# A change to a kernel

A Trainium2 kernel in raw Bass. Each change is traced through the code before it is run; then its result is given, and at the end why.

## The inputs

The reference program's inputs, by name, type and shape:

~~~text
x: float32 [16, 128, 128]
ctx_1024: float32 [16, 77, 128]
mask_1x1xSxS_ik0: int32 [1, 1, 128, 128]
L0_xattn_sa_qw: float32 [128, 128]
L0_xattn_sa_qb: float32 [128]
L0_xattn_sa_kw: float32 [128, 128]
L0_xattn_sa_kb: float32 [128]
L0_xattn_sa_vw: float32 [128, 128]
L0_xattn_sa_vb: float32 [128]
L0_xattn_sa_ow: float32 [128, 128]
L0_xattn_sa_ob: float32 [128]
L0_xattn_ca_qw: float32 [128, 128]
L0_xattn_ca_qb: float32 [128]
L0_xattn_ca_kw: float32 [128, 128]
L0_xattn_ca_kb: float32 [128]
L0_xattn_ca_vw: float32 [128, 128]
L0_xattn_ca_vb: float32 [128]
L0_xattn_ca_ow: float32 [128, 128]
L0_xattn_ca_ob: float32 [128]
L0_xattn_w1: float32 [128, 512]
L0_xattn_b1: float32 [512]
L0_xattn_w2: float32 [512, 128]
L0_xattn_b2: float32 [128]
L0_xattn_g1: float32 [128]
L0_xattn_be1: float32 [128]
L0_xattn_g2: float32 [128]
L0_xattn_be2: float32 [128]
L0_xattn_g3: float32 [128]
L0_xattn_be3: float32 [128]
L1_xattn_gamma: float32 [128]
L1_xattn_beta: float32 [128]
~~~

## The kernel

This version passes the check below. Parts that the changes do not touch are left out, as marked.

~~~python
from contextlib import ExitStack
import concourse.bass as bass
from concourse import mybir
F32 = mybir.dt.float32
BF16 = mybir.dt.bfloat16
I32 = mybir.dt.int32
ALU = mybir.AluOpType
ACT = mybir.ActivationFunctionType
AX_X = mybir.AxisListType.X
AX_XY = mybir.AxisListType.XY
P = 128
NH = 16
HD = 8
UNITS = 4
RH = 4
RG = 2
HR = 32
HALVES = 2
RP = P // RG
G = 2
MASKED = -float(2 ** 48)
LN_EPS = 1e-5
DEN_EPS = 1e-6
VW = 32
C_SQB, C_SKB, C_CQB, C_CKB, C_B1, C_G1, C_E1, C_G2, C_E2, C_G3, C_E3 = 0, 1, 2, 3, 4, 8, 9, 10, 11, 12, 13
C_SVB, C_CVB = 14, 15
N_COLS = 16
R_SOB, R_COB, R_B2, R_G1, R_E1, R_G2, R_E2, R_G3, R_E3, R_GAM, R_BET = range(11)
N_ROWS = 11
W_SQ, W_SK, W_SV, W_CK, W_SO, W_CO, W_CQ, W_CV, W_1, W_2 = 0, 1, 2, 3, 4, 5, 6, 7, 8, 12
N_W = 16
def decoder_layer_kernel(nc, x, x_t, ctx_n, ctx_t, mask_q, mask_k, weights, cols, rows, ident, out):
    B, S, D = x.shape
    SK = ctx_n.shape[1]
    NG = B // G
    NF = 4
    SCALE = 1.0 / float(HD) ** 0.5
    KLEN = {"s": S, "c": SK}
    CT = 4
    K_COPIES = {"s": 2, "c": 3}
    NEXT, SELF, CROSS, TAIL, LAST = -1, 0, 1, 2, 3
    FINAL = NG - 1 + TAIL
    def static(i):
        return isinstance(i, int)
    def on(i, first):
        return 0 <= i - first < NG if static(i) else True
    def begun(i, first):
        return min(max(i - first, 0), NG) if static(i) else i - first
# ... lines 49 to 52 left out
    JOB_STAGES = [SELF, SELF, CROSS, CROSS]
    def job_index(i, k):
        return count(i, JOB_STAGES, k)
# ... lines 56 to 66 left out
    PROJ_USES = [
# ... lines 68 to 71 left out
    USE_NAMES = [name for name, *_ in PROJ_USES]
    def bank_of(name):
        return USE_NAMES.index(name) % 2
    def use_index(i, name):
        bank = bank_of(name)
        return count(i, [stage for _, stage, *_ in PROJ_USES[bank::2]], USE_NAMES[bank::2].index(name))
    def uses_at(i, k, u):
        return [name for name, stage, *at in PROJ_USES if tuple(at) == (k, u) and on(i, stage)]
    def wait_reuse(eng, sem, value):
        if not static(value) or value > 0:
            eng.wait_ge(sem, value)
    def run_iterations(iteration):
        for i in range(NEXT, NG + LAST):
            iteration(i)
    with ExitStack() as ctx:
        def sb(name, shape, dt=F32):
            return ctx.enter_context(nc.sbuf_tensor(name, shape, dt))
        def psum(name, shape, dt=F32):
            return ctx.enter_context(nc.psum_tensor(name, shape, dt))
        def sem(name):
            return ctx.enter_context(nc.semaphore(name))
        w_sb = sb("w_sb", [P, N_W, P])
        col_sb = sb("col_sb", [P, N_COLS])
        row_sb = sb("row_sb", [P, N_ROWS, P])
        id_f = sb("id_f", [P, P])
# ... lines 97 to 102 left out
        bias_k = sb("bias_k", [P, RG, S], BF16)
        neg_half = sb("neg_half", [P, G])
        warm = sb("warm", [P, G])
        zeros_b = sb("zeros_b", [P, P], BF16)
        res_bias = sb("res_bias", [P, 2, P])
        vb_wide = sb("vb_wide", [P, 2, P])
        out_bias = sb("out_bias", [P, 2, P])
# ... lines 110 to 113 left out
        r3 = sb("r3", [P, B, D])
        o_all = sb("o_all", [P, B, D])
# ... lines 116 to 146 left out
        x3 = sb("x3", [P, G, D])
        st6_f = sb("st6_f", [P, G, 6])
        mv_f = sb("mv_f", [P, G, 2])
        var_f = sb("var_f", [P, G])
        rstd_f = sb("rstd_f", [P, G])
        y3 = sb("y3", [P, G, D])
        y3_g = sb("y3_g", [P, G, D])
        x3_t = sb("x3_t", [P, G, S])
        e_q = sb("e_q", [P, G, S])
        phi_q = sb("phi_q", [P, G, S])
        e_k = sb("e_k", [SK, G, D])
        phi_k = sb("phi_k", [SK, G, D])
        kv_sb = sb("kv_sb", [P, G, D + 1])
        den = sb("den", [P, G])
        rec4 = sb("rec4", [P, G])
        x4 = sb("x4", [P, G, D])
        st6_l = sb("st6_l", [P, G, 6])
        mv_l = sb("mv_l", [P, G, 2])
        var_l = sb("var_l", [P, G])
        rstd_l = sb("rstd_l", [P, G])
        y4 = sb("y4", [P, G, D])
        y4_g = sb("y4_g", [P, G, D])
        s1_ps = [psum(f"s1_ps{n}", [P, RH * S]) for n in range(2)]
        s2_ps = [psum(f"s2_ps{n}", [P, RH * S]) for n in range(2)]
        av_ps = psum("av_ps", [P, 2 * S])
        post_ps = psum("post_ps", [P, 4, S])
        proj_ps = [psum(f"proj_ps{n}", [P, RH * S]) for n in range(2)]
        names = """w_first w_second w_rest cols_in rows_in ident_in mask_in x_loaded0 x_loaded1 xt_loaded0 xt_loaded1 ct_loaded0 ct_loaded1 ct_loaded2 ct_loaded3 cn_loaded
# ... lines 175 to 180 left out
            hi_sqk hi_cq hi_ck spread_sq spread_sk spread_cq spread_ck
            st3_ready mv3_ready var3_ready rstd3_ready y3_ready y3g_ready r3_ready
            relq_ready expq_ready phiq_ready relk_ready expk_ready phik_ready
            up_early relu_early down_early x3_early st3_early
            den_ready rec4_ready st4_ready mv4_ready var4_ready rstd4_ready y4_ready y4g_ready out_ready"""
        M = {n: sem(n) for n in names.split()}
        def first_b(i):
            return 1 if i == FINAL else 0
        up_early_ps = [s2_ps[n][:, 0:2 * S].rearrange("p (c n) -> p c n", c=2) for n in range(2)]
        down_early_ps = s1_ps[1][:, 0:D]
        nmt_ps = s1_ps[1][:, 0:S // 2].bitcast(BF16)
        def wait_full(eng, i, name):
            eng.wait_ge(M[f"proj_full{bank_of(name)}"], use_index(i, name) + 1)
        def wait_read(eng, i, name):
            eng.wait_ge(M[f"proj_read{bank_of(name)}"], use_index(i, name) + 1)
        def full(name):
            return M[f"proj_full{bank_of(name)}"]
        def read(name):
            return M[f"proj_read{bank_of(name)}"]
# ... lines 200 to 224 left out
        def _(sp):
            def load_xt(g):
                sp.dma_start(xt_in[:, g % 2, :, :], x_t[bass.ds(g, 1)].rearrange("a p b n -> (a p) b n")).then_inc(
                    M[f"xt_loaded{g % 2}"], 16)
            def spread_q(i, name, kind, g):
                wait_read(sp, i, name)
                s2_done(sp, kind, g - 2)
                spread_q_rows(sp, kind, g, (2, 3) if hi_on_scalar(kind, g) else range(4))
# ... lines 233 to 235 left out
            def load_cn(g):
# ... lines 237 to 240 left out
                sp.dma_start(cn_in[:, :, 0:D], ctx_n[bass.ds(g * G, G)].rearrange("b k d -> k b d")).then_inc(
                    M["cn_loaded"], 16)
            def settle():
                sp.nop(nofuse=True)
            load_xt(0)
            sp.dma_start(w_sb[:, 0:2, :], weights[:, 0:2, :]).then_inc(M["w_first"], 16)
            sp.dma_start(mask_q_i[:], mask_q).then_inc(M["mask_in"], 16)
            sp.dma_start(w_sb[:, 2:6, :], weights[:, 2:6, :]).then_inc(M["w_second"], 16)
# ... lines 249 to 252 left out
            def late_loads():
                load_xt(1)
                load_ct(1)
                sp.dma_start(row_sb[:], rows.unsqueeze(0).to_broadcast([P, N_ROWS, P])).then_inc(M["rows_in"], 16)
                load_x(0)
                sp.dma_start(w_sb[:, 6:N_W, :], weights[:, 6:N_W, :]).then_inc(M["w_rest"], 16)
            def iteration(i):
# ... lines 260 to 276 left out
                        late_loads()
                if on(i, LAST):
                    g = i - LAST
                    sp.wait_ge(M["out_ready"], g + 1)
                    settle()
                    sp.dma_start(out[bass.ds(g * G, G)].rearrange("b p d -> p b d"),
                                 o_all[:, bass.ds(g * G, G), :]).then_inc(M["stored"], 16)
                if on(i, NEXT):
                    wait_read(sp, i, "svck")
                    spread_k(sp, "c", i - NEXT)
                if on(i + 1, TAIL):
                    load_cn(i + 1 - TAIL)
                if on(i, SELF):
                    spread_q(i, "cq", "c", i - SELF)
            run_iterations(iteration)
            sp.wait_ge(M["stored"], 16 * NG)
        @block.tensor
        def _(pe):
            def keep_busy(n, bank=s2_ps[0]):
                for _ in range(n):
                    nc.tensor.matmul(bank[:, :], zeros_b[:], zeros_b[:].unsqueeze(1).to_broadcast([P, RH, S]),
                                     start=True, stop=True, skip_group_check=True)
# ... lines 299 to 327 left out
            def transpose_max(job):
                pe.wait_ge(M["nm_ready"], job + 1)
                wait_reuse(pe, M["maxt_ready"], job)
                nc.tensor.transpose(nmt_ps, nm_parts[:], id_b[:]).then_inc(M["nmt_ready"], 1)
# ... lines 332 to 380 left out
            def open_bank(i, name):
                wait_reuse(pe, read(name), use_index(i, name))
                return proj_ps[bank_of(name)]
# ... lines 384 to 441 left out
            def transpose_y3(i):
                pe.wait_ge(M["y3_ready"], i - TAIL + 1)
                bank = open_bank(i, "yt")
                for b in range(G):
                    last = nc.tensor.transpose(bank[:, b * S:(b + 1) * S], y3[:, b, :], id_f[:])
                last.then_inc(full("yt"), 1)
            def linear_attention(i):
                pe.wait_ge(M["phiq_ready"], i - TAIL + 1)
                bank = open_bank(i, "la")
                for b in range(G):
                    last = nc.tensor.matmul(bank[:, b * (D + 1):(b + 1) * (D + 1)], phi_q[:, b, :], kv_sb[:, b, :],
                                            start=True, stop=True)
                last.then_inc(full("la"), 1)
            TAIL_BLANKS = {(0, "y"): 3, (0, "pv"): 2, (0, "end"): 1,
                           (1, "scores"): 1, (1, "y"): 3, (1, "pv"): 1, (1, "end"): 2,
                           (3, "y"): 2, (3, "pv"): 2, (3, "att"): 1, (3, "proj"): 2, (3, "end"): 2,
                           (4, "scores"): 2, (4, "y"): 2, (4, "pv"): 2, (4, "proj"): 1,
                           (5, "scores"): 1, (5, "y"): 1, (5, "end"): 3,
                           (6, "scores"): 2, (6, "y"): 4, (6, "pv"): 2, (6, "end"): 2,
                           (7, "scores"): 5}
            def blanks(i, k, at):
                slot = 4 * (i - NG) + k
                if (slot, at) in TAIL_BLANKS:
                    keep_busy(TAIL_BLANKS[slot, at], (s2_ps if slot < 2 else s1_ps)[0])
            def light_work(i, k, u):
                prev_y = schedule(i, k)[3]
                for name in uses_at(i, k, u):
                    if name[0] == "y" and name != "yt":
                        transpose_y(i, name, prev_y[3])
                    elif name == "cv":
                        project_v(open_bank(i, "cv"), W_CV, ct_in[:, (i - CROSS) % CT, :, :], SK).then_inc(full("cv"), 1)
                    elif name == "svck":
                        g = i - NEXT
                        if static(i) and i == NEXT:
                            pe.wait_ge(M["w_second"], 16)
                        pe.wait_ge(M[f"ct_loaded{g % CT}"], 16 * (g // CT + 1))
                        bank = open_bank(i, "svck")
                        project_v(bank, W_SV, xt_in[:, g % 2, :, :], S)
                        project_t(bank, W_CK, ct_in[:, g % CT, :, :], G * S, G * SK).then_inc(full("svck"), 1)
                        if static(i) and i == NEXT:
                            fold_value_bias()
                    elif name == "sqk":
                        pe.wait_ge(M[f"xt_loaded{(i - NEXT) % 2}"], 16 * ((i - NEXT) // 2 + 1))
                        project_qk(i, "sqk", W_SQ, W_SK, xt_in[:, (i - NEXT) % 2, :, :], S)
                    elif name == "cq":
                        wait_read(pe, i, "ys0")
                        wait_read(pe, i, "ys1")
                        project_t(open_bank(i, "cq"), W_CQ, x1_t[:], 0, G * S).then_inc(full("cq"), 1)
                    elif name == "h01":
                        wait_read(pe, i, "yc0")
                        wait_read(pe, i, "yc1")
                        mlp_up(i, "h01", 0)
                    elif name == "h23":
                        mlp_up(i, "h23", 2)
                    elif name == "ff":
                        mlp_down(i)
                    elif name == "kv":
                        context_kv(i)
                    elif name == "yt":
                        transpose_y3(i)
                    elif name == "la":
                        linear_attention(i)
            def iteration(i):
                for k in range(4):
# ... lines 506 to 549 left out
                        transpose_max(nxt[3])
                    light_work(i, k, 3)
                    light_work(i, k, 4)
                    blanks(i, k, "end")
            run_iterations(iteration)
        @block.scalar
        def _(act):
            act.dma_start(id_f[:], ident).then_inc(M["ident_in"], 16)
# ... lines 558 to 562 left out
            def col(c):
                return col_sb[:, c:c + 1]
# ... lines 565 to 617 left out
            def relu_early(i, n):
# ... lines 619 to 621 left out
                for h in range(2):
                    last = nc.scalar.activation(hid[:, 2 * n + h, 0, :], up_early_ps[n][:, h, :], ACT.Relu,
                                                bias=col(C_B1 + 2 * n + h))
                last.then_inc(M["relu_early"], 1)
            def light_work(i, k, u):
                if (k, u) == (0, 4) and on(i, TAIL):
                    act.wait_ge(M["cn_loaded"], 16 * (i - TAIL + 1))
                    wait_reuse(act, M["phik_ready"], i - TAIL)
                    nc.scalar.activation(e_k[:], cn_in[:, :, 0:D], ACT.Relu, scale=-1.0).then_inc(M["relk_ready"], 1)
                    act.wait_ge(M["relk_ready"], i - TAIL + 1)
                    nc.scalar.activation(e_k[:], e_k[:], ACT.Exp, scale=-1.0).then_inc(M["expk_ready"], 1)
                for name in uses_at(i, k, u):
                    bank = proj_ps[bank_of(name)]
                    if name[0] == "y" and name != "yt":
                        scale_y(i, name)
                    elif name == "sqk":
                        wait_full(act, i, "sqk")
                        split_hi(i, "sqk", i - NEXT, "sq", 0, C_SQB)
                        split_hi(i, "sqk", i - NEXT, "sk", G * S, C_SKB).then_inc(M["hi_sqk"], 1)
                        if i == NEXT:
                            wait_read(act, i, "sqk")
                            spread_k(act, "s", 0)
                    elif name == "cv":
                        store_v(i, "cv", "c").then_inc(read("cv"), 1)
                    elif name == "svck":
                        store_v(i, "svck", "s")
                        split_hi(i, "svck", i - NEXT, "ck", G * S, C_CKB).then_inc(M["hi_ck"], 1)
                    elif name == "cq":
                        wait_full(act, i, "cq")
                        split_hi(i, "cq", i - SELF, "cq", 0, C_CQB).then_inc(M["hi_cq"], 1)
                        if hi_on_scalar("c", i - SELF):
                            act.wait_ge(M["hi_cq"], i - SELF + 1)
                            s2_done(act, "c", i - SELF - 2)
                            spread_q_rows(act, "c", i - SELF, (0, 1))
                    elif name == "h01":
                        relu(i, name, 0)
                    elif name == "h23":
                        relu(i, name, 2)
                    elif name == "kv":
                        wait_full(act, i, "kv")
                        if not static(i) or i > TAIL:
                            wait_full(act, i - 1, "la")
                        nc.scalar.copy(kv_sb[:], bank[:, 0:G * (D + 1)].rearrange("p (b n) -> p b n", b=G)).then_inc(
                            read("kv"), 1)
                    elif name == "yt":
                        wait_full(act, i, "yt")
                        wait_reuse(act, M["phiq_ready"], i - TAIL)
                        nc.scalar.activation(x3_t[:], bank[:, 0:G * S].rearrange("p (b n) -> p b n", b=G),
                                             ACT.Identity, bias=col(C_E3), scale=col(C_G3)).then_inc(read("yt"), 1)
                        wait_read(act, i, "yt")
                        nc.scalar.activation(e_q[:], x3_t[:], ACT.Relu, scale=-1.0).then_inc(M["relq_ready"], 1)
                        act.wait_ge(M["relq_ready"], i - TAIL + 1)
                        nc.scalar.activation(e_q[:], e_q[:], ACT.Exp, scale=-1.0).then_inc(M["expq_ready"], 1)
# ... lines 675 to 699 left out
        def _(dve):
# ... lines 701 to 716 left out
            dve.wait_ge(M["cols_in"], 16)
            nc.vector.tensor_copy(vb_wide[:], col_sb[:, C_SVB:C_SVB + 2].unsqueeze(2).to_broadcast([P, 2, P])).then_inc(
                M["vb_ready"], 1)
            dve.wait_ge(M["mask_in"], 32)
            nc.vector.tensor_scalar(bias_k[:], mask_k_i[:], 0.0, MASKED, ALU.is_equal, ALU.mult)
            nc.vector.tensor_scalar(bias_q[:], mask_q_i[:], 0.0, MASKED, ALU.is_equal, ALU.mult).then_inc(
                M["bias_set"], 1)
            def col(c):
                return col_sb[:, c:c + 1]
# ... lines 726 to 775 left out
            def split_lo(i, name, key, at, c):
                n = lo[key].shape[2]
                return nc.vector.scalar_tensor_tensor(
                    lo[key][:], proj_ps[bank_of(name)][:, at:at + G * n].rearrange("p (b n) -> p b n", b=G),
                    col(c), hi[key][:], ALU.add, ALU.subtract)
            def norm_stats(src, st, mom, names, g, b0=0):
                s_st, s_mv = names
                for b in range(b0, G):
                    last = nc.vector.bn_stats(st[:, b, :], src[:, b, :])
                last.then_inc(M[s_st], 1)
                dve.wait_ge(M[s_st], g + 1)
                dve.nop(nofuse=True)
                for b in range(b0, G):
                    last = nc.vector.bn_aggr(mom[:, b, :], st[:, b, :])
                last.then_inc(M[s_mv], 1)
# ... lines 791 to 794 left out
                    last = nc.vector.tensor_tensor(out_bias[:, n, :], av_ps[:, n * P:(n + 1) * P], row_sb[:, r, :],
                                                   ALU.add)
                last.then_inc(M["fold_read"], 1)
            def finish_last(g):
                dve.wait_ge(M["rstd4_ready"], g + 1)
                for b in range(G):
                    last = nc.vector.tensor_scalar(y4[:, b, :], x4[:, b, :], mv_l[:, b, 0:1], rstd_l[:, b:b + 1],
                                                   ALU.subtract, ALU.mult)
                last.then_inc(M["y4_ready"], 1)
                dve.wait_ge(M["y4_ready"], g + 1)
                nc.vector.tensor_tensor(y4_g[:], y4[:], row_sb[:, R_GAM:R_GAM + 1, :].to_broadcast([P, G, P]),
                                        ALU.mult).then_inc(M["y4g_ready"], 1)
                dve.wait_ge(M["y4g_ready"], g + 1)
                nc.vector.tensor_tensor(o_all[:, bass.ds(g * G, G), :], y4_g[:],
                                        row_sb[:, R_BET:R_BET + 1, :].to_broadcast([P, G, P]), ALU.add).then_inc(
                    M["out_ready"], 1)
            def early_residual(i):
                dve.wait_ge(M["down_early"], 1)
                dve.wait_ge(M["res_ready"], job_index(i, 0) - 1)
                nc.vector.tensor_tensor(x3[:, 0:1, :], down_early_ps.unsqueeze(1), r2[:, bass.ds((i - TAIL) * G, 1), :],
                                        ALU.add).then_inc(M["x3_early"], 1)
                dve.wait_ge(M["x3_early"], 1)
                nc.vector.bn_stats(st6_f[:, 0, :], x3[:, 0, :]).then_inc(M["st3_early"], 1)
                dve.wait_ge(M["st3_early"], 1)
                dve.nop(nofuse=True)
                nc.vector.bn_aggr(mv_f[:, 0, :], st6_f[:, 0, :])
            def light_work(i, k, u):
                g = i - TAIL
                if (i, k, u) == (FINAL, 1, 0):
                    early_residual(i)
                if (k, u) == (0, 0) and on(i, LAST):
                    wait_read(dve, i - 1, "la")
                    norm_stats(x4, st6_l, mv_l, ("st4_ready", "mv4_ready"), i - LAST)
                    if i - LAST == NG - 1:
                        finish_last(i - LAST)
                if (k, u) == (0, 4) and on(i, NEXT):
                    dve.wait_ge(M["hi_sqk"], i - NEXT + 1)
                    split_lo(i, "sqk", "sq", 0, C_SQB)
                    split_lo(i, "sqk", "sk", G * S, C_SKB).then_inc(read("sqk"), 1)
                if (k, u) == (1, 1) and on(i, TAIL):
                    dve.wait_ge(M["expk_ready"], g + 1)
                    nc.vector.scalar_tensor_tensor(phi_k[:], e_k[:], 1.0, cn_in[:, :, 0:D], ALU.subtract,
                                                   ALU.max).then_inc(M["phik_ready"], 1)
                if (k, u) == (2, -1) and on(i, TAIL):
                    wait_full(dve, i, "ff")
                    dve.wait_ge(M["res_ready"], job_index(i, 0))
                    b0 = first_b(i)
                    nc.vector.tensor_tensor(x3[:, b0:G, :],
                                            proj_ps[bank_of("ff")][:, b0 * D:G * D].rearrange("p (b d) -> p b d", d=D),
                                            r2[:, bass.ds(g * G + b0, G - b0), :], ALU.add).then_inc(read("ff"), 1)
                if (k, u) == (2, 1) and on(i, TAIL):
                    wait_read(dve, i, "ff")
                    norm_stats(x3, st6_f, mv_f, ("st3_ready", "mv3_ready"), g, first_b(i))
                if (k, u) == (2, 2) and on(i, TAIL):
                    dve.wait_ge(M["rstd3_ready"], g + 1)
                    wait_reuse(dve, M["y3g_ready"], g)
                    for b in range(G):
                        last = nc.vector.tensor_scalar(y3[:, b, :], x3[:, b, :], mv_f[:, b, 0:1], rstd_f[:, b:b + 1],
                                                       ALU.subtract, ALU.mult)
                    last.then_inc(M["y3_ready"], 1)
                if (k, u) == (2, 4) and on(i, NEXT):
                    dve.wait_ge(M["hi_ck"], i - NEXT + 1)
                    split_lo(i, "svck", "ck", G * S, C_CKB).then_inc(read("svck"), 1)
                if (k, u) == (3, 1) and on(i, TAIL):
                    dve.wait_ge(M["expq_ready"], g + 1)
                    nc.vector.scalar_tensor_tensor(phi_q[:], e_q[:], 1.0, x3_t[:], ALU.subtract, ALU.max).then_inc(
                        M["phiq_ready"], 1)
                if (k, u) == (3, 3) and on(i, SELF):
                    dve.wait_ge(M["hi_cq"], i - SELF + 1)
                    split_lo(i, "cq", "cq", 0, C_CQB).then_inc(read("cq"), 1)
                if (k, u) == (3, 4) and on(i, TAIL):
                    wait_full(dve, i, "la")
                    la = proj_ps[bank_of("la")][:, 0:G * (D + 1)].rearrange("p (b n) -> p b n", b=G)
                    nc.vector.tensor_scalar(den[:], la[:, :, D], DEN_EPS, None, ALU.add).then_inc(M["den_ready"], 1)
                    dve.wait_ge(M["den_ready"], g + 1)
                    nc.vector.reciprocal(rec4[:], den[:]).then_inc(M["rec4_ready"], 1)
                    dve.wait_ge(M["rec4_ready"], g + 1)
                    dve.wait_ge(M["r3_ready"], g + 1)
                    wait_reuse(dve, M["y4_ready"], g)
                    for b in range(G):
                        last = nc.vector.scalar_tensor_tensor(x4[:, b, :].unsqueeze(1), la[:, b:b + 1, 0:D],
                                                              rec4[:, b:b + 1], r3[:, bass.ds(g * G + b, 1), :],
                                                              ALU.mult, ALU.add)
                    last.then_inc(read("la"), 1)
# ... lines 879 to 911 left out
        def _(pool):
# ... lines 913 to 916 left out
            def row(r, n):
                return row_sb[:, r:r + 1, :].to_broadcast([P, n, P])
# ... lines 919 to 923 left out
            def first_residual(g):
                pool.wait_ge(M[f"x_loaded{g % 2}"], 16 * (g // 2 + 1))
                nc.gpsimd.tensor_tensor(r0[:, bass.ds(g * G, G), :], x_all[:, bass.ds(g * G, G), :],
                                        out_bias[:, 0:1, :].to_broadcast([P, G, P]), ALU.add).then_inc(M["r0_ready"], 1)
            def inverse_root(kind, b, g, job):
                pool.wait_ge(M["mv_ready"], job + 1)
                nc.gpsimd.tensor_scalar(var_e[:, b, :], mv[:, b, 1:2], LN_EPS, None, ALU.add).then_inc(M["var_ready"], 1)
                pool.wait_ge(M["var_ready"], job + 1)
                nc.gpsimd.tensor_tensor(rstd[:, b, :], var_e[:, b, :], neg_half[:, 0:1], ALU.pow).then_inc(
                    M["rstd_ready"], 1)
            def next_residual(kind, b, g, job):
                gain, n, res = (R_G1, 0, r1) if kind == "s" else (R_G2, 1, r2)
                pool.wait_ge(M["yn_ready"], job + 1)
                nc.gpsimd.tensor_tensor(y_g[:], y_n[:, b, :], row_sb[:, gain, :], ALU.mult).then_inc(M["yg_ready"], 1)
                pool.wait_ge(M["yg_ready"], job + 1)
                nc.gpsimd.tensor_tensor(res[:, bass.ds(g * G + b, 1), :], y_g[:].unsqueeze(1),
                                        res_bias[:, n:n + 1, :], ALU.add).then_inc(M["res_ready"], 1)
            def last_norm(g):
                pool.wait_ge(M["mv4_ready"], g + 1)
                nc.gpsimd.tensor_scalar(var_l[:], mv_l[:, :, 1], LN_EPS, None, ALU.add).then_inc(M["var4_ready"], 1)
                pool.wait_ge(M["var4_ready"], g + 1)
                nc.gpsimd.tensor_tensor(rstd_l[:], var_l[:], neg_half[:], ALU.pow).then_inc(M["rstd4_ready"], 1)
                if g == NG - 1:
                    return
                pool.wait_ge(M["rstd4_ready"], g + 1)
                for b in range(G):
                    last = nc.gpsimd.tensor_scalar(y4[:, b, :], x4[:, b, :], mv_l[:, b, 0:1], rstd_l[:, b:b + 1],
                                                   ALU.subtract, ALU.mult)
                last.then_inc(M["y4_ready"], 1)
                pool.wait_ge(M["y4_ready"], g + 1)
                nc.gpsimd.tensor_tensor(y4_g[:], y4[:], row(R_GAM, G), ALU.mult).then_inc(M["y4g_ready"], 1)
                pool.wait_ge(M["y4g_ready"], g + 1)
                nc.gpsimd.tensor_tensor(o_all[:, bass.ds(g * G, G), :], y4_g[:], row(R_BET, G), ALU.add).then_inc(
                    M["out_ready"], 1)
            def iteration(i):
                g = i - TAIL
                for k in range(4):
                    cur, nxt, prev, prev_y = schedule(i, k)
                    if k == 0 and on(i, SELF):
                        first_residual(i - SELF)
                    if k == 2 and on(i, TAIL):
                        pool.wait_ge(M["mv3_ready"], g + 1)
                        nc.gpsimd.tensor_scalar(var_f[:], mv_f[:, :, 1], LN_EPS, None, ALU.add).then_inc(
                            M["var3_ready"], 1)
                        pool.wait_ge(M["var3_ready"], g + 1)
                        nc.gpsimd.tensor_tensor(rstd_f[:], var_f[:], neg_half[:], ALU.pow).then_inc(
                            M["rstd3_ready"], 1)
                    if prev:
                        inverse_root(*prev)
                    if prev and i == FINAL:
                        next_residual(*prev)
                    if k == 0 and on(i, LAST):
                        last_norm(i - LAST)
                    if prev and i != FINAL:
                        next_residual(*prev)
                    if k == 2 and on(i, TAIL):
                        pool.wait_ge(M["y3_ready"], g + 1)
                        nc.gpsimd.tensor_tensor(y3_g[:], y3[:], row(R_G3, G), ALU.mult).then_inc(M["y3g_ready"], 1)
                        pool.wait_ge(M["y3g_ready"], g + 1)
                        nc.gpsimd.tensor_tensor(r3[:, bass.ds(g * G, G), :], y3_g[:], row(R_E3, G), ALU.add).then_inc(
                            M["r3_ready"], 1)
            run_iterations(iteration)
def kernel(**inputs):
    import numpy as np
# ... lines 988 to 1020 left out
    args = [nc.dram_tensor("in_" + n, v.shape, mybir.dt.from_np(v.dtype), kind="ExternalInput").ap()
            for n, v in data.items()]
    out = nc.dram_tensor("out", (b, s, d), F32, kind="ExternalOutput").ap()
# ... lines 1024 to 1027 left out
~~~

## The check

Each version is built for the chip and then run in the instruction-level simulator with its race detector on. The run must end, and the outputs must be finite and agree with the reference within bounds. A version can fail by a data race, a semaphore race, a deadlock, NaN or inf, wrong values, a read of memory that it has not written, or a refusal by the build. The simulator fills memory that was never written with NaN and refuses most reads of bytes that still belong to an earlier tile.

## Change 1, to the kernel above

~~~diff
--- before.py
+++ after.py
@@ -103,6 +103,7 @@
         bias_k = sb("bias_k", [P, RG, S], BF16)
         neg_half = sb("neg_half", [P, G])
         warm = sb("warm", [P, G])
+        neg_third = sb("neg_third", [P, 2])
         zeros_b = sb("zeros_b", [P, P], BF16)
         res_bias = sb("res_bias", [P, 2, P])
         vb_wide = sb("vb_wide", [P, 2, P])
@@ -181,13 +182,17 @@
             hi_sqk hi_cq hi_ck spread_sq spread_sk spread_cq spread_ck
             st3_ready mv3_ready var3_ready rstd3_ready y3_ready y3g_ready r3_ready
             relq_ready expq_ready phiq_ready relk_ready expk_ready phik_ready
-            up_early relu_early down_early x3_early st3_early
+            up_early relu_early down_early x3_early st3_early mv3_early var3_early rstd3_early y3_early y3g_early r3_early
+            yt_early relq_early expq_early x3t_early phiq_early kv_early la_early den_early rec4_early x4_early
+            st4_early mv4_early var4_early rstd4_early y4_early y4g_early out_early neg_set x3t_ready
             den_ready rec4_ready st4_ready mv4_ready var4_ready rstd4_ready y4_ready y4g_ready out_ready"""
         M = {n: sem(n) for n in names.split()}
         def first_b(i):
             return 1 if i == FINAL else 0
         up_early_ps = [s2_ps[n][:, 0:2 * S].rearrange("p (c n) -> p c n", c=2) for n in range(2)]
         down_early_ps = s1_ps[1][:, 0:D]
+        yt_early_ps = s2_ps[0][:, 0:S]
+        la_early_ps = s2_ps[1][:, 0:D + 1]
         nmt_ps = s1_ps[1][:, 0:S // 2].bitcast(BF16)
         def wait_full(eng, i, name):
             eng.wait_ge(M[f"proj_full{bank_of(name)}"], use_index(i, name) + 1)
@@ -242,6 +247,9 @@
                     M["cn_loaded"], 16)
             def settle():
                 sp.nop(nofuse=True)
+            def store(b0, n):
+                sp.dma_start(out[bass.ds(b0, n)].rearrange("b p d -> p b d"),
+                             o_all[:, bass.ds(b0, n), :]).then_inc(M["stored"], 16)
             load_xt(0)
             sp.dma_start(w_sb[:, 0:2, :], weights[:, 0:2, :]).then_inc(M["w_first"], 16)
             sp.dma_start(mask_q_i[:], mask_q).then_inc(M["mask_in"], 16)
@@ -277,10 +285,13 @@
                         late_loads()
                 if on(i, LAST):
                     g = i - LAST
+                    if g == NG - 1:
+                        sp.wait_ge(M["out_early"], 1)
+                        settle()
+                        store(g * G, 1)
                     sp.wait_ge(M["out_ready"], g + 1)
                     settle()
-                    sp.dma_start(out[bass.ds(g * G, G)].rearrange("b p d -> p b d"),
-                                 o_all[:, bass.ds(g * G, G), :]).then_inc(M["stored"], 16)
+                    store(g * G + first_b(i - 1), G - first_b(i - 1))
                 if on(i, NEXT):
                     wait_read(sp, i, "svck")
                     spread_k(sp, "c", i - NEXT)
@@ -289,7 +300,7 @@
                 if on(i, SELF):
                     spread_q(i, "cq", "c", i - SELF)
             run_iterations(iteration)
-            sp.wait_ge(M["stored"], 16 * NG)
+            sp.wait_ge(M["stored"], 16 * (NG + 1))
         @block.tensor
         def _(pe):
             def keep_busy(n, bank=s2_ps[0]):
@@ -442,23 +453,31 @@
             def transpose_y3(i):
                 pe.wait_ge(M["y3_ready"], i - TAIL + 1)
                 bank = open_bank(i, "yt")
-                for b in range(G):
+                for b in range(first_b(i), G):
                     last = nc.tensor.transpose(bank[:, b * S:(b + 1) * S], y3[:, b, :], id_f[:])
                 last.then_inc(full("yt"), 1)
             def linear_attention(i):
                 pe.wait_ge(M["phiq_ready"], i - TAIL + 1)
                 bank = open_bank(i, "la")
-                for b in range(G):
+                for b in range(first_b(i), G):
                     last = nc.tensor.matmul(bank[:, b * (D + 1):(b + 1) * (D + 1)], phi_q[:, b, :], kv_sb[:, b, :],
                                             start=True, stop=True)
                 last.then_inc(full("la"), 1)
+            def transpose_y3_early():
+                pe.wait_ge(M["y3_early"], 1)
+                nc.tensor.transpose(yt_early_ps, y3[:, 0, :], id_f[:]).then_inc(M["yt_early"], 1)
+            def linear_attention_early(i):
+                wait_read(pe, i, "kv")
+                pe.wait_ge(M["phiq_early"], 1)
+                nc.tensor.matmul(la_early_ps, phi_q[:, 0, :], kv_sb[:, 0, :], start=True, stop=True,
+                                 skip_group_check=True).then_inc(M["la_early"], 1)
             TAIL_BLANKS = {(0, "y"): 3, (0, "pv"): 2, (0, "end"): 1,
                            (1, "scores"): 1, (1, "y"): 3, (1, "pv"): 1, (1, "end"): 2,
                            (3, "y"): 2, (3, "pv"): 2, (3, "att"): 1, (3, "proj"): 2, (3, "end"): 2,
                            (4, "scores"): 2, (4, "y"): 2, (4, "pv"): 2, (4, "proj"): 1,
-                           (5, "scores"): 1, (5, "y"): 1, (5, "end"): 3,
-                           (6, "scores"): 2, (6, "y"): 4, (6, "pv"): 2, (6, "end"): 2,
-                           (7, "scores"): 5}
+                           (5, "scores"): 1, (5, "y"): 1, (5, "end"): 1,
+                           (6, "proj"): 5, (6, "end"): 1,
+                           (7, "scores"): 2}
             def blanks(i, k, at):
                 slot = 4 * (i - NG) + k
                 if (slot, at) in TAIL_BLANKS:
@@ -550,7 +569,11 @@
                         transpose_max(nxt[3])
                     light_work(i, k, 3)
                     light_work(i, k, 4)
+                    if (i, k) == (FINAL, 1):
+                        transpose_y3_early()
                     blanks(i, k, "end")
+                    if (i, k) == (FINAL, 2):
+                        linear_attention_early(i)
             run_iterations(iteration)
         @block.scalar
         def _(act):
@@ -623,7 +646,17 @@
                     last = nc.scalar.activation(hid[:, 2 * n + h, 0, :], up_early_ps[n][:, h, :], ACT.Relu,
                                                 bias=col(C_B1 + 2 * n + h))
                 last.then_inc(M["relu_early"], 1)
+            def query_exp_early():
+                act.wait_ge(M["yt_early"], 1)
+                act.wait_ge(M["neg_set"], 1)
+                nc.scalar.activation(e_q[:, 0, :], yt_early_ps, ACT.Relu, bias=neg_third[:, 1:2],
+                                     scale=neg_third[:, 0:1]).then_inc(M["relq_early"], 1)
+                act.wait_ge(M["relq_early"], 1)
+                nc.scalar.activation(e_q[:, 0, :], e_q[:, 0, :], ACT.Exp, scale=-1.0).then_inc(M["expq_early"], 1)
             def light_work(i, k, u):
+                if (i, k, u) == (FINAL, 2, 0):
+                    act.wait_ge(M["phiq_ready"], i - TAIL)
+                    query_exp_early()
                 if (k, u) == (0, 4) and on(i, TAIL):
                     act.wait_ge(M["cn_loaded"], 16 * (i - TAIL + 1))
                     wait_reuse(act, M["phik_ready"], i - TAIL)
@@ -666,6 +699,14 @@
                     elif name == "yt":
                         wait_full(act, i, "yt")
                         wait_reuse(act, M["phiq_ready"], i - TAIL)
+                        if i == FINAL:
+                            act.wait_ge(M["neg_set"], 1)
+                            nc.scalar.activation(e_q[:, 1, :], bank[:, S:2 * S], ACT.Relu, bias=neg_third[:, 1:2],
+                                                 scale=neg_third[:, 0:1]).then_inc(M["relq_ready"], 1)
+                            act.wait_ge(M["relq_ready"], i - TAIL + 1)
+                            nc.scalar.activation(e_q[:, 1, :], e_q[:, 1, :], ACT.Exp, scale=-1.0).then_inc(
+                                M["expq_ready"], 1)
+                            continue
                         nc.scalar.activation(x3_t[:], bank[:, 0:G * S].rearrange("p (b n) -> p b n", b=G),
                                              ACT.Identity, bias=col(C_E3), scale=col(C_G3)).then_inc(read("yt"), 1)
                         wait_read(act, i, "yt")
@@ -717,6 +758,8 @@
             dve.wait_ge(M["cols_in"], 16)
             nc.vector.tensor_copy(vb_wide[:], col_sb[:, C_SVB:C_SVB + 2].unsqueeze(2).to_broadcast([P, 2, P])).then_inc(
                 M["vb_ready"], 1)
+            nc.vector.tensor_scalar(neg_third[:], col_sb[:, C_G3:C_G3 + 2], -1.0, None, ALU.mult).then_inc(
+                M["neg_set"], 1)
             dve.wait_ge(M["mask_in"], 32)
             nc.vector.tensor_scalar(bias_k[:], mask_k_i[:], 0.0, MASKED, ALU.is_equal, ALU.mult)
             nc.vector.tensor_scalar(bias_q[:], mask_q_i[:], 0.0, MASKED, ALU.is_equal, ALU.mult).then_inc(
@@ -795,19 +838,16 @@
                     last = nc.vector.tensor_tensor(out_bias[:, n, :], av_ps[:, n * P:(n + 1) * P], row_sb[:, r, :],
                                                    ALU.add)
                 last.then_inc(M["fold_read"], 1)
-            def finish_last(g):
-                dve.wait_ge(M["rstd4_ready"], g + 1)
-                for b in range(G):
-                    last = nc.vector.tensor_scalar(y4[:, b, :], x4[:, b, :], mv_l[:, b, 0:1], rstd_l[:, b:b + 1],
-                                                   ALU.subtract, ALU.mult)
-                last.then_inc(M["y4_ready"], 1)
-                dve.wait_ge(M["y4_ready"], g + 1)
-                nc.vector.tensor_tensor(y4_g[:], y4[:], row_sb[:, R_GAM:R_GAM + 1, :].to_broadcast([P, G, P]),
-                                        ALU.mult).then_inc(M["y4g_ready"], 1)
-                dve.wait_ge(M["y4g_ready"], g + 1)
-                nc.vector.tensor_tensor(o_all[:, bass.ds(g * G, G), :], y4_g[:],
-                                        row_sb[:, R_BET:R_BET + 1, :].to_broadcast([P, G, P]), ALU.add).then_inc(
-                    M["out_ready"], 1)
+            def finish_last(g, b, rstd_ready, y_ready, yg_ready, done):
+                dve.wait_ge(*rstd_ready)
+                nc.vector.tensor_scalar(y4[:, b, :], x4[:, b, :], mv_l[:, b, 0:1], rstd_l[:, b:b + 1],
+                                        ALU.subtract, ALU.mult).then_inc(y_ready[0], 1)
+                dve.wait_ge(*y_ready)
+                nc.vector.tensor_tensor(y4_g[:, b, :], y4[:, b, :], row_sb[:, R_GAM, :], ALU.mult).then_inc(
+                    yg_ready[0], 1)
+                dve.wait_ge(*yg_ready)
+                nc.vector.tensor_tensor(o_all[:, bass.ds(g * G + b, 1), :], y4_g[:, b:b + 1, :],
+                                        row_sb[:, R_BET:R_BET + 1, :], ALU.add).then_inc(done, 1)
             def early_residual(i):
                 dve.wait_ge(M["down_early"], 1)
                 dve.wait_ge(M["res_ready"], job_index(i, 0) - 1)
@@ -817,16 +857,47 @@
                 nc.vector.bn_stats(st6_f[:, 0, :], x3[:, 0, :]).then_inc(M["st3_early"], 1)
                 dve.wait_ge(M["st3_early"], 1)
                 dve.nop(nofuse=True)
-                nc.vector.bn_aggr(mv_f[:, 0, :], st6_f[:, 0, :])
+                nc.vector.bn_aggr(mv_f[:, 0, :], st6_f[:, 0, :]).then_inc(M["mv3_early"], 1)
+            def standardise_early(i):
+                dve.wait_ge(M["rstd3_early"], 1)
+                wait_reuse(dve, M["y3g_ready"], i - TAIL)
+                nc.vector.tensor_scalar(y3[:, 0, :], x3[:, 0, :], mv_f[:, 0, 0:1], rstd_f[:, 0:1], ALU.subtract,
+                                        ALU.mult).then_inc(M["y3_early"], 1)
+            def third_t(src, b):
+                return nc.vector.tensor_scalar(x3_t[:, b, :], src, col(C_G3), col(C_E3), ALU.mult, ALU.add)
+            def query_map(b):
+                return nc.vector.scalar_tensor_tensor(phi_q[:, b, :], e_q[:, b, :], 1.0, x3_t[:, b, :], ALU.subtract,
+                                                      ALU.max)
+            def divide_early(i):
+                dve.wait_ge(M["la_early"], 1)
+                nc.vector.tensor_scalar(den[:, 0:1], la_early_ps[:, D:D + 1], DEN_EPS, None, ALU.add).then_inc(
+                    M["den_early"], 1)
+                dve.wait_ge(M["den_early"], 1)
+                nc.vector.reciprocal(rec4[:, 0:1], den[:, 0:1]).then_inc(M["rec4_early"], 1)
+                dve.wait_ge(M["rec4_early"], 1)
+                dve.wait_ge(M["r3_early"], 1)
+                wait_reuse(dve, M["y4_ready"], i - TAIL)
+                nc.vector.scalar_tensor_tensor(x4[:, 0:1, :], la_early_ps[:, 0:D].unsqueeze(1), rec4[:, 0:1],
+                                               r3[:, bass.ds((i - TAIL) * G, 1), :], ALU.mult, ALU.add).then_inc(
+                    M["x4_early"], 1)
+            def last_stats_early():
+                dve.wait_ge(M["x4_early"], 1)
+                nc.vector.bn_stats(st6_l[:, 0, :], x4[:, 0, :]).then_inc(M["st4_early"], 1)
+                dve.wait_ge(M["st4_early"], 1)
+                dve.nop(nofuse=True)
+                nc.vector.bn_aggr(mv_l[:, 0, :], st6_l[:, 0, :]).then_inc(M["mv4_early"], 1)
             def light_work(i, k, u):
                 g = i - TAIL
                 if (i, k, u) == (FINAL, 1, 0):
                     early_residual(i)
                 if (k, u) == (0, 0) and on(i, LAST):
                     wait_read(dve, i - 1, "la")
-                    norm_stats(x4, st6_l, mv_l, ("st4_ready", "mv4_ready"), i - LAST)
+                    norm_stats(x4, st6_l, mv_l, ("st4_ready", "mv4_ready"), i - LAST, first_b(i - 1))
                     if i - LAST == NG - 1:
-                        finish_last(i - LAST)
+                        finish_last(NG - 1, 0, (M["rstd4_early"], 1), (M["y4_early"], 1), (M["y4g_early"], 1),
+                                    M["out_early"])
+                        finish_last(NG - 1, 1, (M["rstd4_ready"], NG), (M["y4_ready"], NG), (M["y4g_ready"], NG),
+                                    M["out_ready"])
                 if (k, u) == (0, 4) and on(i, NEXT):
                     dve.wait_ge(M["hi_sqk"], i - NEXT + 1)
                     split_lo(i, "sqk", "sq", 0, C_SQB)
@@ -835,6 +906,8 @@
                     dve.wait_ge(M["expk_ready"], g + 1)
                     nc.vector.scalar_tensor_tensor(phi_k[:], e_k[:], 1.0, cn_in[:, :, 0:D], ALU.subtract,
                                                    ALU.max).then_inc(M["phik_ready"], 1)
+                if (i, k, u) == (FINAL, 1, 4):
+                    standardise_early(i)
                 if (k, u) == (2, -1) and on(i, TAIL):
                     wait_full(dve, i, "ff")
                     dve.wait_ge(M["res_ready"], job_index(i, 0))
@@ -845,17 +918,32 @@
                 if (k, u) == (2, 1) and on(i, TAIL):
                     wait_read(dve, i, "ff")
                     norm_stats(x3, st6_f, mv_f, ("st3_ready", "mv3_ready"), g, first_b(i))
+                if (i, k, u) == (FINAL, 2, 2):
+                    wait_reuse(dve, M["phiq_ready"], g)
+                    dve.wait_ge(M["yt_early"], 1)
+                    third_t(yt_early_ps, 0).then_inc(M["x3t_early"], 1)
+                    dve.wait_ge(M["x3t_early"], 1)
+                    dve.wait_ge(M["expq_early"], 1)
+                    query_map(0).then_inc(M["phiq_early"], 1)
                 if (k, u) == (2, 2) and on(i, TAIL):
                     dve.wait_ge(M["rstd3_ready"], g + 1)
                     wait_reuse(dve, M["y3g_ready"], g)
-                    for b in range(G):
+                    for b in range(first_b(i), G):
                         last = nc.vector.tensor_scalar(y3[:, b, :], x3[:, b, :], mv_f[:, b, 0:1], rstd_f[:, b:b + 1],
                                                        ALU.subtract, ALU.mult)
                     last.then_inc(M["y3_ready"], 1)
                 if (k, u) == (2, 4) and on(i, NEXT):
                     dve.wait_ge(M["hi_ck"], i - NEXT + 1)
                     split_lo(i, "svck", "ck", G * S, C_CKB).then_inc(read("svck"), 1)
-                if (k, u) == (3, 1) and on(i, TAIL):
+                if (i, k, u) == (FINAL, 3, 1):
+                    wait_full(dve, i, "yt")
+                    third_t(proj_ps[bank_of("yt")][:, S:2 * S], 1).then_inc(M["x3t_ready"], 1)
+                    divide_early(i)
+                    dve.wait_ge(M["x3t_ready"], 1)
+                    dve.wait_ge(M["expq_ready"], g + 1)
+                    query_map(1).then_inc(M["phiq_ready"], 1)
+                    last_stats_early()
+                elif (k, u) == (3, 1) and on(i, TAIL):
                     dve.wait_ge(M["expq_ready"], g + 1)
                     nc.vector.scalar_tensor_tensor(phi_q[:], e_q[:], 1.0, x3_t[:], ALU.subtract, ALU.max).then_inc(
                         M["phiq_ready"], 1)
@@ -865,13 +953,15 @@
                 if (k, u) == (3, 4) and on(i, TAIL):
                     wait_full(dve, i, "la")
                     la = proj_ps[bank_of("la")][:, 0:G * (D + 1)].rearrange("p (b n) -> p b n", b=G)
-                    nc.vector.tensor_scalar(den[:], la[:, :, D], DEN_EPS, None, ALU.add).then_inc(M["den_ready"], 1)
+                    b0 = first_b(i)
+                    nc.vector.tensor_scalar(den[:, b0:G], la[:, b0:G, D], DEN_EPS, None, ALU.add).then_inc(
+                        M["den_ready"], 1)
                     dve.wait_ge(M["den_ready"], g + 1)
-                    nc.vector.reciprocal(rec4[:], den[:]).then_inc(M["rec4_ready"], 1)
+                    nc.vector.reciprocal(rec4[:, b0:G], den[:, b0:G]).then_inc(M["rec4_ready"], 1)
                     dve.wait_ge(M["rec4_ready"], g + 1)
                     dve.wait_ge(M["r3_ready"], g + 1)
                     wait_reuse(dve, M["y4_ready"], g)
-                    for b in range(G):
+                    for b in range(b0, G):
                         last = nc.vector.scalar_tensor_tensor(x4[:, b, :].unsqueeze(1), la[:, b:b + 1, 0:D],
                                                               rec4[:, b:b + 1], r3[:, bass.ds(g * G + b, 1), :],
                                                               ALU.mult, ALU.add)
@@ -938,13 +1028,14 @@
                 pool.wait_ge(M["yg_ready"], job + 1)
                 nc.gpsimd.tensor_tensor(res[:, bass.ds(g * G + b, 1), :], y_g[:].unsqueeze(1),
                                         res_bias[:, n:n + 1, :], ALU.add).then_inc(M["res_ready"], 1)
-            def last_norm(g):
+            def last_root(g, b0=0):
                 pool.wait_ge(M["mv4_ready"], g + 1)
-                nc.gpsimd.tensor_scalar(var_l[:], mv_l[:, :, 1], LN_EPS, None, ALU.add).then_inc(M["var4_ready"], 1)
+                nc.gpsimd.tensor_scalar(var_l[:, b0:G], mv_l[:, b0:G, 1], LN_EPS, None, ALU.add).then_inc(
+                    M["var4_ready"], 1)
                 pool.wait_ge(M["var4_ready"], g + 1)
-                nc.gpsimd.tensor_tensor(rstd_l[:], var_l[:], neg_half[:], ALU.pow).then_inc(M["rstd4_ready"], 1)
-                if g == NG - 1:
-                    return
+                nc.gpsimd.tensor_tensor(rstd_l[:, b0:G], var_l[:, b0:G], neg_half[:, b0:G], ALU.pow).then_inc(
+                    M["rstd4_ready"], 1)
+            def last_scaled(g):
                 pool.wait_ge(M["rstd4_ready"], g + 1)
                 for b in range(G):
                     last = nc.gpsimd.tensor_scalar(y4[:, b, :], x4[:, b, :], mv_l[:, b, 0:1], rstd_l[:, b:b + 1],
@@ -952,9 +1043,30 @@
                 last.then_inc(M["y4_ready"], 1)
                 pool.wait_ge(M["y4_ready"], g + 1)
                 nc.gpsimd.tensor_tensor(y4_g[:], y4[:], row(R_GAM, G), ALU.mult).then_inc(M["y4g_ready"], 1)
+            def last_shifted(g):
                 pool.wait_ge(M["y4g_ready"], g + 1)
                 nc.gpsimd.tensor_tensor(o_all[:, bass.ds(g * G, G), :], y4_g[:], row(R_BET, G), ALU.add).then_inc(
                     M["out_ready"], 1)
+            def first_roots_early(i):
+                pool.wait_ge(M["mv3_early"], 1)
+                nc.gpsimd.tensor_scalar(var_f[:, 0:1], mv_f[:, 0:1, 1], LN_EPS, None, ALU.add).then_inc(
+                    M["var3_early"], 1)
+                pool.wait_ge(M["var3_early"], 1)
+                nc.gpsimd.tensor_tensor(rstd_f[:, 0:1], var_f[:, 0:1], neg_half[:, 0:1], ALU.pow).then_inc(
+                    M["rstd3_early"], 1)
+                pool.wait_ge(M["y3_early"], 1)
+                nc.gpsimd.tensor_tensor(y3_g[:, 0, :], y3[:, 0, :], row_sb[:, R_G3, :], ALU.mult).then_inc(
+                    M["y3g_early"], 1)
+                pool.wait_ge(M["y3g_early"], 1)
+                nc.gpsimd.tensor_tensor(r3[:, bass.ds((i - TAIL) * G, 1), :], y3_g[:, 0:1, :],
+                                        row_sb[:, R_E3:R_E3 + 1, :], ALU.add).then_inc(M["r3_early"], 1)
+            def last_root_early():
+                pool.wait_ge(M["mv4_early"], 1)
+                nc.gpsimd.tensor_scalar(var_l[:, 0:1], mv_l[:, 0:1, 1], LN_EPS, None, ALU.add).then_inc(
+                    M["var4_early"], 1)
+                pool.wait_ge(M["var4_early"], 1)
+                nc.gpsimd.tensor_tensor(rstd_l[:, 0:1], var_l[:, 0:1], neg_half[:, 0:1], ALU.pow).then_inc(
+                    M["rstd4_early"], 1)
             def iteration(i):
                 g = i - TAIL
                 for k in range(4):
@@ -963,25 +1075,38 @@
                         first_residual(i - SELF)
                     if k == 2 and on(i, TAIL):
                         pool.wait_ge(M["mv3_ready"], g + 1)
-                        nc.gpsimd.tensor_scalar(var_f[:], mv_f[:, :, 1], LN_EPS, None, ALU.add).then_inc(
+                        b0 = first_b(i)
+                        nc.gpsimd.tensor_scalar(var_f[:, b0:G], mv_f[:, b0:G, 1], LN_EPS, None, ALU.add).then_inc(
                             M["var3_ready"], 1)
                         pool.wait_ge(M["var3_ready"], g + 1)
-                        nc.gpsimd.tensor_tensor(rstd_f[:], var_f[:], neg_half[:], ALU.pow).then_inc(
+                        nc.gpsimd.tensor_tensor(rstd_f[:, b0:G], var_f[:, b0:G], neg_half[:, b0:G], ALU.pow).then_inc(
                             M["rstd3_ready"], 1)
+                    if (i, k) == (FINAL, 0):
+                        last_root(i - LAST)
+                        last_scaled(i - LAST)
                     if prev:
                         inverse_root(*prev)
                     if prev and i == FINAL:
                         next_residual(*prev)
-                    if k == 0 and on(i, LAST):
-                        last_norm(i - LAST)
+                    if (i, k) == (FINAL, 0):
+                        first_roots_early(i)
+                        last_shifted(i - LAST)
+                    elif k == 0 and i == FINAL + 1:
+                        last_root_early()
+                        last_root(i - LAST, 1)
+                    elif k == 0 and on(i, LAST):
+                        last_root(i - LAST)
+                        last_scaled(i - LAST)
+                        last_shifted(i - LAST)
                     if prev and i != FINAL:
                         next_residual(*prev)
                     if k == 2 and on(i, TAIL):
                         pool.wait_ge(M["y3_ready"], g + 1)
-                        nc.gpsimd.tensor_tensor(y3_g[:], y3[:], row(R_G3, G), ALU.mult).then_inc(M["y3g_ready"], 1)
+                        nc.gpsimd.tensor_tensor(y3_g[:, b0:G, :], y3[:, b0:G, :], row(R_G3, G - b0),
+                                                ALU.mult).then_inc(M["y3g_ready"], 1)
                         pool.wait_ge(M["y3g_ready"], g + 1)
-                        nc.gpsimd.tensor_tensor(r3[:, bass.ds(g * G, G), :], y3_g[:], row(R_E3, G), ALU.add).then_inc(
-                            M["r3_ready"], 1)
+                        nc.gpsimd.tensor_tensor(r3[:, bass.ds(g * G + b0, G - b0), :], y3_g[:, b0:G, :],
+                                                row(R_E3, G - b0), ALU.add).then_inc(M["r3_ready"], 1)
             run_iterations(iteration)
 def kernel(**inputs):
     import numpy as np
~~~

### Trace

1. The hunks in order.
- SBUF gains `neg_third` [P, 2].
- 26 new semaphore names are added. `yt_early_ps` is `s2_ps[0][:, 0:S]`, and `la_early_ps` is `s2_ps[1][:, 0:D + 1]`.
- SP gets `store(b0, n)`. The last group is stored in two halves, and the final wait becomes `16 * (NG + 1)`.
- PE: `yt` and `la` skip b=0 at FINAL. Early versions run at the end of k=1 and k=2. The blanks change.
- ACT: `query_exp_early` runs at (FINAL, 2, 0). The FINAL `yt` branch writes only `e_q[:, 1, :]` and continues.
- DVE: `neg_third` is written. `standardise_early`, `third_t`, `query_map`, `divide_early` and `last_stats_early` are added. `finish_last` is done per b.
- Pool: `last_norm` is split in three, `first_roots_early` and `last_root_early` are added, and the group operations start at b0.

2. Operands. `neg_third` copies columns 12 and 13 (`C_G3`, `C_E3`), times -1, after `cols_in`. ACT computes relu(-g*y - e), which is relu(-x3), and then exp of its negative, matching the old formula. `third_t` computes g*y + e on DVE. Both ACT uses wait on `neg_set`. Pool's new operands are all SBUF. `la_early_ps` is 129 fp32, which is 516 bytes in one bank. The SBUF growth is 8 bytes of data per partition. The semaphore total cannot be formed because names are left out; the Trainium skill gives 256 per core.

3. Does Pool block itself at FINAL, k=0? Its order is `last_root(NG-2)`, `last_scaled`, `inverse_root(prev)`, `next_residual(prev)`, `first_roots_early`, `last_shifted`. `mv4_ready` >= NG-1 is met by DVE at (0, 0) of FINAL. The last cross job appears to be the one at k=3 of iteration NG, hence `prev` at FINAL k=0, although `schedule` is left out. Its residual is therefore issued before `first_roots_early`. `mv3_early` comes from DVE (1, 0), and `y3_early` from DVE (1, 4), which needs `rstd3_early` and `y3g_ready` >= NG-1 from the previous iteration. No printed DVE line before (1, 4) waits for something later on Pool. The chain runs forward.

4. Is `y3[:, 0, :]` overwritten while PE still transposes the previous group? DVE waited for `down_early` in `early_residual`. PE issues that after the previous iteration's `yt`, and matmuls complete in program order by the Trainium skill's TensorE page. The Pool reader is closed by `wait_reuse(dve, M["y3g_ready"], i - TAIL)`.

5. `s2_ps[0]` and `s2_ps[1]`: who used them last? The early MLP halves did, read by ACT with `relu_early`, and `down_early` consumes `hid`. DVE's wait on `down_early` leads to `y3_early` and so to `transpose_y3_early`. That orders ACT's reads before the new write, subject to the hidden `down_early` waiting on both halves. The blanks in slots 4 to 7 use `s1_ps[0]`, since `slot < 2` is false, so they do not destroy either early result.

6. `yt` at FINAL. The `continue` skips the old increment `.then_inc(read("yt"), 1)`, and DVE increments `x3t_ready` instead. Does anyone need that count on `proj_read`? `open_bank(i, "la")` waits for `use_index(i, "la")` reads, and DVE later does `wait_read(dve, i - 1, "la")`. If `yt` and `la` have the same parity in `PROJ_USES`, both hang. The list is left out. The printed steps show DVE handling `svck` at (2, 4), then `cq` at (3, 3), then `la` at (3, 4), with y transposes spread among them. One plausible order is `yt`, a y use, `cq`, `la`, which puts `yt` and `la` in different banks. Another hint is that ACT's explicit `wait_full(act, i - 1, "la")` before the `kv` copy would be redundant if `kv` shared the bank of `la`. Neither hint settles where `yt` lies. With opposite parity no printed later use opens the `yt` bank, so the missing increment is harmless. The point stays open.

7. `e_q`, `x3_t`, `phi_q`. `e_q[:, 0, :]` is written at (2, 0) after `phiq_ready` >= NG-1, so the last reader is done. `x3_t[:, 0, :]` is written after the same count. `phi_q[:, 0, :]` follows `yt_early`, which PE issues after the previous `la`. The b=1 halves are guarded by `wait_full(dve, i, "yt")` and `x3t_ready` plus `expq_ready`. Each RAW has its own semaphore.

8. Concurrent reads of one bank. ACT's Relu and DVE's `third_t(yt_early_ps, 0)` both wait only for `yt_early`; nothing printed orders them. The same holds for `wait_full(dve, i, "yt")` against ACT's Relu on the `yt` projection bank. The Trainium skill's PSUM page says two engines on one bank and quadrant collide even when both read. These are reads against reads, so no value depends on their order. Whether the check's detector counts such a pair as a bank conflict is not shown. The `split_hi` and `split_lo` pairs are serialised, but by their data dependence. This is a real risk on the chip.

9. `linear_attention_early`: `kv_sb` is ordered by `wait_read(pe, i, "kv")` and `phi_q` by `phiq_early`. DVE at (3, 1) waits for `yt` full and then `la_early`. PE reaches both without needing `phiq_ready` NG, which DVE gives only afterwards: the ordinary `la` follows the `la_early` matmul as long as its slot is in k=3. No cycle appears.

10. `x4[:, 0:1, :]` is written after `y4_ready` >= NG-1, so Pool has read the old `x4` and `mv_l`. That also protects `mv_l[:, 0, :]` in `last_stats_early`. At FINAL+1 the normal statistics start at `first_b(i - 1)` = 1. `finish_last` for b=0 waits for `rstd4_early`, which Pool issues after the previous group's `y4_g` and `o_all` work. For b=1 it waits for count NG of `rstd4_ready`, given by `last_root(NG-1, 1)`. `y4_ready` and `y4g_ready` each go from NG-1 to NG, with one increment from DVE.

11. Pool's b0 halves: `var_f[:, 1:2]` and `rstd_f[:, 1:2]` are separate bytes from the early column, and `r3` b=0 has `r3_early` before `divide_early`. The k=2 `b0` is defined before its later use in the same k.

12. Stores: groups 0 to NG-2 give one store each and the last gives two, so NG+1 increments of 16 meet the wait. `first_b(i - 1)` is 1 only for the last group, so the ranges are g*G and g*G+1, each written before its store.

13. Weighing. The printed data and semaphore chains close. Two risks remain: the dropped `read("yt")` count, fatal only with one parity of a hidden list, and the unordered ACT and DVE reads of one PSUM bank. The riskiest new access whose order closes is the write of `y3[:, 0, :]` at (1, 4), closed by `dve.wait_ge(M["down_early"], 1)` and the `y3g_ready` wait. The forecast is a narrow pass.

Verdict before the run: it passes the check (chance of passing: 57 in 100).

### Result

The version failed with a data race.

~~~text
PsumBankConflict: PSUM bank conflict (core 0): DVE READ(s2_ps0) and the earlier Activation READ(s2_ps0) both use PSUM bank 2, partitions 0-31, and nothing orders them: the earlier instruction is Activation instruction #379 and engine DVE is only synchronized with Activation instructions through #378.
Prior Instruction I-4905 : ACT Activation wait:S[neg_set]>=1 out=[dt.float32@e_q_set:[[256, 128], [1, 128]]] in=[dt.float32@s2_ps0_set:[[512, 128], [1, 128]], dt.float32@neg_third_set+1:[[2, 128], [1, 1]], dt.float32@neg_third_set:[[2, 128], [1, 1]], 0] func=ActivationFunctionType.Relu  update:S[relq_early]++1
Current Instruction I-6276 : DVE TensorScalarPtr wait:S[yt_early]>=1 out=[dt.float32@x3_t_set:[[256, 128], [1, 128]]] in=[dt.float32@s2_ps0_set:[[512, 128], [1, 128]], dt.float32@col_sb_set+12:[[16, 128], [1, 1]], dt.float32@col_sb_set+13:[[16, 128], [1, 1]]] op0=AluOpType.mult reverse0=False op1=AluOpType.add reverse1=False apply_transpose=False is_tensor_scalar_addr=False is_scalar_tensor_tensor=False is_tensor_tensor_scan=False negate_second_output=False  update:S[x3t_early]++1
~~~

## Trying a fix

Step 8 found this fault: Activation #379 (I-4905, Relu) and DVE I-6276 (`third_t(yt_early_ps, 0)`) both read `s2_ps0`, bank 2, with DVE synchronized only through #378. DVE must wait for `relq_early`. The step's second pair, on the `yt` projection bank, needs `relq_ready`.

~~~diff
--- before.py
+++ after.py
@@ -922,4 +922,5 @@
                     wait_reuse(dve, M["phiq_ready"], g)
                     dve.wait_ge(M["yt_early"], 1)
+                    dve.wait_ge(M["relq_early"], 1)
                     third_t(yt_early_ps, 0).then_inc(M["x3t_early"], 1)
                     dve.wait_ge(M["x3t_early"], 1)
@@ -938,4 +939,5 @@
                 if (i, k, u) == (FINAL, 3, 1):
                     wait_full(dve, i, "yt")
+                    dve.wait_ge(M["relq_ready"], g + 1)
                     third_t(proj_ps[bank_of("yt")][:, S:2 * S], 1).then_inc(M["x3t_ready"], 1)
                     divide_early(i)
~~~

Each Relu increments its semaphore on completion, so each DVE read now follows the ACT read of its bank. Neither Relu needs the DVE result behind the new wait, and DVE already waits for the later exponentials, so no cycle is expected. No space or count changes. The main risk is the open point of step 6, the dropped `read("yt")` count, which could hang if `yt` and `la` share a bank. That seems less likely than a pass. Chance of passing: 80 in 100.

The patched version passed the check.

The run confirms that the patched version passes, so the dropped `read("yt")` count hangs nothing there; it was not run on a chip. The patch cures the fault. The kept waits for `yt_early` and for the full `yt` bank are now redundant. Given up is the overlap of each Relu with its `third_t`, and `divide_early` now starts after the second Relu. ACT could perhaps wait for `x3t_early` and `x3t_ready` instead; that order was not run, and whether it closes a cycle depends on left-out lines, since DVE reaches its first `third_t` only after `wait_full(dve, i, "ff")`. The message names only the first pair; the second is read from the code. No run tested either added wait alone.

## Why change 1 failed

The rule that decides the case is on the Trainium skill's PSUM page: two engines in one bank and quadrant at once collide, reads against reads included. A shared wait on PE's write releases both readers and orders neither against the other.

Before the change only ACT read the `yt` transposes in PSUM. DVE took `x3_t` from SBUF, behind `expq_ready`, and `s2_ps[0]` held no early transpose.

A chip would be harmed whenever the reads overlap: the page reports `PSUM_COLLISION`, status 1004 and mostly wrong data for colliding readers.

The trace in hindsight. Step 8 had both pairs and cited the page that forbids them, but left open whether the detector counts reads against reads, and step 13 reduced a pair that the page's rule forbids to a risk. The page's rule, with the two readers behind one wait, was enough to weigh the forecast toward a failure, although the check's wording names a data race and does not mention PSUM bank conflicts. Step 8's remark that no value depends on the order holds only for reads that do not overlap; overlapping ones mostly return wrong data.

Step 1 counts 26 new semaphore names; the diff adds 25.

Step 4 leans on where `down_early` is issued, which is not printed. A printed chain closes it: in the previous iteration DVE waited for `expq_ready`, which ACT gives only after `wait_full(act, i, "yt")`.

Step 6 left the dropped `read("yt")` increment open. The patched version has the same `continue` and passed, so the missing count did no harm there.

To carry over. When a change gives two engines accesses to one PSUM bank and quadrant, check that one starts only after a semaphore shows the other's access complete; a shared wait on the PE write does not order two readers against each other, and reads against reads still conflict.
